# A change to a kernel

A Trainium2 kernel in raw Bass. Each change is traced through the code before it is run; then its result is given, and at the end why.

## The inputs

From the reference program:

~~~python
kernel_name = 'mk_metaformer_d1_conv_nhwc256_r2_f0bee3'
~~~

The reference program's inputs, by name, type and shape:

~~~text
x: float32 [4, 56, 56, 128]
L0_conv_w_reduce: float32 [128, 32]
L0_conv_gamma: float32 [32]
L0_conv_beta: float32 [32]
L0_conv_mean: float32 [32]
L0_conv_var: float32 [32]
L0_conv_w_span: float32 [32, 784]
L0_conv_b_span: float32 [784]
L0_ffn_gate_w: float32 [128, 8]
L0_ffn_gate_b: float32 [8]
L0_ffn_W1: float32 [8, 128, 256]
L0_ffn_b1: float32 [8, 256]
L0_ffn_W2: float32 [8, 256, 128]
L0_ffn_b2: float32 [8, 128]
~~~

## The kernel

This version passes the check below. Parts that the changes do not touch are left out, as marked.

~~~python
from contextlib import ExitStack
import concourse.bass as bass
from concourse import mybir
F32 = mybir.dt.float32
F32R = mybir.dt.float32r
U32 = mybir.dt.uint32
ALU = mybir.AluOpType
ACT = mybir.ActivationFunctionType
AX = mybir.AxisListType
def metaformer_kernel(nc, x, w_reduce, gamma, beta, mean, var, w_span, b_span,
                      gate_w, gate_b, W1, b1, W2, b2, out):
    B, H, W, C = x.shape
    CR = w_reduce.shape[1]
    E = gate_w.shape[1]
    HID = W1.shape[2]
    K = 7
    PAD = K // 2
    G = w_span.shape[1] // (K * K)
    CG = C // G
    assert B == 4 and C == 128 and CR == 32 and HID == 2 * 128
    T = 2 * W
    R = 4
    N = R * T
    QN = H // R
    STEPS = 2 * R
    assert STEPS == E
    WP = W + 2 * PAD
    HP = H + 2 * PAD
    JS = [(0, 4), (4, 3)]
    FOLDS = [2, 2]
    ROWC = K * C
    KR = 3 * CR + 2
    LN1_EPS, LN2_EPS, BN_EPS = 1e-6, 1e-5, 1e-3
    def group(q, bo, d):
        return q + (bo + d) // 2, (bo + d) % 2
    def exists(q):
        return not isinstance(q, int) or 0 <= q < QN
    def some(value):
        return not isinstance(value, int) or value > 0
    ctx = ExitStack()
    with ctx:
        def sb(name, shape, dt=F32):
            return ctx.enter_context(nc.sbuf_tensor(name, shape, dt))
        def bank(name):
            return ctx.enter_context(nc.psum_tensor(name, [128, 512], F32))
        def sem(name):
            return ctx.enter_context(nc.semaphore(name))
        ident = sb("ident", [128, 128])
        minus_half = sb("minus_half", [128, R])
        wred3 = sb("wred3", [128, 3 * CR])
        bn_in = sb("bn_in", [3 * CR, 4])
        bn_ve = sb("bn_ve", [3 * CR, 1])
        bn_rs = sb("bn_rs", [3 * CR, 1])
        bn_scale = sb("bn_scale", [3 * CR, 1])
        bn_ms = sb("bn_ms", [3 * CR, 1])
        bn_bias = sb("bn_bias", [3 * CR, 1])
        wk = sb("wk", [KR, K * K * G], F32R)
        wk_lo = sb("wk_lo", [KR, K * K * G], F32R)
        w1_hi = sb("w1_hi", [128, E * HID], F32R)
        w1_lo = sb("w1_lo", [128, E * HID], F32R)
        b1_t = sb("b1_t", [128, E * 2])
        w2_t = sb("w2_t", [128, E * 2 * C])
        b2_rows = sb("b2_rows", [R * E, R * C])
        gate_raw = sb("gate_raw", [128, E])
        gate_hi = sb("gate_hi", [128, E], F32R)
        gate_lo = sb("gate_lo", [128, E], F32R)
        gate_bias = sb("gate_bias", [128, R * E])
# ... lines 68 to 81 left out
        prod = [sb(f"prod{i}", [128, JS[i % 2][1] * ROWC]) for i in range(4)]
        convT = sb("convT", [128, N])
        x_res = [sb(f"x_res{i}", [128, R * C]) for i in range(2)]
        t_row = sb("t_row", [128, R * C])
# ... lines 86 to 107 left out
        cw = [sb(f"cw{i}", [128, R * E]) for i in range(2)]
        cwT = sb("cwT", [R * E, T])
        hT = [[sb(f"hT{i}{f}", [128, N]) for f in range(2)] for i in range(2)]
        acc = [sb(f"acc{i}", [128, R * C]) for i in range(2)]
        kg_bank = [bank("kg0"), bank("kg1")]
        conv_bank = bank("conv")
        misc = bank("misc")
        h_bank = [bank("h0"), bank("h1")]
        y_bank = [bank("y0"), bank("y1")]
        consts_in = sem("consts_in")
        wk_row_in = sem("wk_row_in")
        x_in_loaded = [sem(f"x_in_loaded{i}") for i in range(2)]
        stage_loaded = [sem(f"stage_loaded{i}") for i in range(2)]
        x_res_loaded = [sem(f"x_res_loaded{i}") for i in range(2)]
        out_stored = [sem(f"out_stored{i}") for i in range(2)]
        pool_const = sem("pool_const")
        bn_step = sem("bn_step")
        bn_pow = sem("bn_pow")
        bn_ready = sem("bn_ready")
        split_step = sem("split_step")
        wk_lo_ready = sem("wk_lo_ready")
        ln1_step = sem("ln1_step")
        mv1_ready = sem("mv1_ready")
        pow1_done = sem("pow1_done")
        rstd1_ready = sem("rstd1_ready")
# ... lines 133 to 145 left out
        t_done = sem("t_done")
# ... lines 147 to 159 left out
        cw_ready = sem("cw_ready")
        cwT_done = sem("cwT_done")
        cwT_ready = sem("cwT_ready")
        b2_done = sem("b2_done")
        acc_init = sem("acc_init")
        h_ready = sem("h_ready")
        gelu_done = sem("gelu_done")
        y_done = sem("y_done")
        acc_done = sem("acc_done")
        wk_raw = prod[1][0:KR, 0:K * K * G]
        w1_raw = prod[0][:, 0:E * HID]
        N_CONSTS = (3 + 12 + 5) + (2 + R + 2 + 2 + R)
        block = ctx.enter_context(nc.Block())
        def image_rows(dram, row, bo, bi):
            return dram[2 * bo + bi, bass.ds(row, R), :, :].rearrange("h w c -> w h c")
        def half_rows(tile, bi):
            return tile[bi:T:2, :].rearrange("w (h c) -> w h c", c=C)
        def shifted(tile, r, j):
            lo = 2 * (r * WP + 2 * PAD - j)
            return tile[:, lo:lo + T]
        def interior(tile):
            return tile.rearrange("p (r w) -> p r w", w=2 * WP)[:, :, 2 * PAD:2 * PAD + T]
        @block.sync
        def _(sp):
            def at(value):
                return value if isinstance(value, int) else sp.snap(value)
            def load_x(row, bo):
                for bi in range(2):
                    sp.dma_start(half_rows(x_in[bo], bi), image_rows(x, row, bo, bi)).then_inc(x_in_loaded[bo], 16)
            def load_stage(q, bo):
                n = 2 * q + bo
                lo = at((bo * HP + PAD) * C + R * C * q)
                if some(n - 1):
                    sp.wait_ge(xt_done, n - 1)
                sp.dma_start(stage[bo][0:T, :], xn[0:T, bass.ds(lo, R * C)]) \
                    .then_inc(stage_loaded[bo], 16)
            def slot(q, bo):
                ql, bl = group(q, bo, 3)
                qx, bx = group(q, bo, 1)
                if exists(qx):
                    row = at(R * ql)
                    sp.wait_ge(xn_ready, 2 * q + bo + 2)
                if exists(ql):
                    load_x(row, bl)
                if exists(qx):
                    load_stage(qx, bx)
                qp, bp = group(q, bo, -1)
                if exists(qp):
                    n = 2 * qp + bp
                    row = at(R * qp)
                    if some(n - 1):
                        sp.wait_ge(t_done, n - 1)
                    for bi in range(2):
                        sp.dma_start(half_rows(x_res[bp], bi), image_rows(x, row, bp, bi)) \
                            .then_inc(x_res_loaded[bp], 16)
                qo, bo_ = group(q, bo, -3)
                if exists(qo):
                    store(qo, bo_)
            def store(q, bo):
                row = at(R * q)
                sp.wait_ge(acc_done, E * (2 * q + bo + 1))
                for bi in (1, 0):
                    sp.dma_start(image_rows(out, row, bo, bi), half_rows(acc[bo], bi)).then_inc(out_stored[bo], 16)
            load_x(0, 0)
            load_x(0, 1)
            for c in range(3):
                sp.dma_start(wred3[:, c * CR:(c + 1) * CR], w_reduce).then_inc(consts_in, 16)
                for v, a in enumerate((gamma, beta, mean, var)):
                    sp.dma_start(bn_in[c * CR:(c + 1) * CR, v:v + 1], a.rearrange("(p a) -> p a", a=1)) \
                        .then_inc(consts_in, 16)
            for c in range(3):
                sp.dma_start(wk_raw[c * CR:(c + 1) * CR, :], w_span).then_inc(consts_in, 16)
            for c in range(2):
                sp.dma_start(wk_raw[3 * CR + c:3 * CR + c + 1, :], b_span.rearrange("(a n) -> a n", a=1)) \
                    .then_inc(consts_in, 16)
            sp.wait_ge(xn_ready, 1)
            load_x(R, 0)
            load_stage(0, 0)
            sp.wait_ge(wk_lo_ready, 1)
            sp.dma_start(wk[KR - 1:KR, :].bitcast(F32), wk_lo[KR - 1:KR, :].bitcast(F32)).then_inc(wk_row_in, 16)
            for q in range(2):
                slot(q, 0)
                slot(q, 1)
            with sp.Fori(2, QN - 2) as q:
                slot(q, 0)
                slot(q, 1)
            for q in range(QN - 2, QN + 1):
                slot(q, 0)
                slot(q, 1)
            store(QN - 1, 1)
            for bo in range(2):
                sp.wait_ge(out_stored[bo], 32 * QN)
        @block.gpsimd
        def _(pool):
            pool.memset(ident[:, :], 0.0).then_inc(pool_const, 1)
            pool.memset(minus_half[:, :], -0.5).then_inc(pool_const, 1)
            for i in range(2):
                pool.memset(rT[i][:, :].bitcast(F32), 0.0).then_inc(pool_const, 1)
            pool.memset(b2_rows[:, :], 0.0).then_inc(pool_const, 1)
            for bo in range(2):
                for top_row in (0, PAD + H):
                    lo = (bo * HP + top_row) * C
                    pool.memset(xn[0:T, lo:lo + PAD * C], 0.0).then_inc(pool_const, 1)
            pool.wait_ge(pool_const, 9)
            pool.affine_select(out=ident[:, :], in_=ident[:, :], compare_op=ALU.not_equal, fill=1.0, base=0,
                               pattern=[[-1, 128]], channel_multiplier=1).then_inc(pool_const, 1)
            pool.wait_ge(pool_const, 10)
            for i in range(2):
                pool.memset(rT[i][3 * CR:KR, :].bitcast(F32), 1.0).then_inc(pool_const, 1)
            pool.wait_ge(pool_const, 12)
            for e in range(E):
                pool.memset(expert_no[:, e:R * E:E], float(e)).then_inc(pool_const, 1)
            pool.wait_ge(bn_step, 1)
            nc.gpsimd.tensor_tensor(bn_rs[:, :], bn_ve[:, :], minus_half[0:3 * CR, 0:1], ALU.pow).then_inc(bn_pow, 1)
            def rstd(n, ve, nm, rs, nb, mv_ready, pow_done, ready, used):
                pool.wait_ge(mv_ready, 2 * n + 2)
                if some(n):
                    pool.wait_ge(used, n)
                nc.gpsimd.tensor_tensor(rs[0:T, :], ve[0:T, :], minus_half[0:T, :], ALU.pow).then_inc(pow_done, 1)
                pool.wait_ge(pow_done, n + 1)
                nc.gpsimd.tensor_tensor(nb[0:T, :], nm[0:T, :], rs[0:T, :], ALU.mult).then_inc(ready, 1)
            def rstd1(q, bo):
                rstd(2 * q + bo, ve1, nm1, rs1, nb1, mv1_ready, pow1_done, rstd1_ready, xn_ready)
            def feat_lo(q, bo):
                n = 2 * q + bo
                pool.wait_ge(feat_read, 2 * n + 2)
                inside = interior(rT[bo][2 * CR:3 * CR, :])
                nc.gpsimd.tensor_tensor(inside, r_lin[2 * CR:3 * CR, :].rearrange("p (r w) -> p r w", w=T),
                                        inside.bitcast(F32), ALU.subtract).then_inc(feat_ready, 1)
                pool.wait_ge(feat_ready, n + 1)
            def folds(q, bo, u):
# ... lines 291 to 300 left out
            def slot(q, bo):
                for u in range(STEPS):
                    if exists(q):
                        folds(q, bo, u)
                    qp, bp = group(q, bo, -1)
                    if u == 2 and exists(qp):
                        rstd(2 * qp + bp, ve2, nm2, rs2, nb2, mv2_ready, pow2_done, rstd2_ready, tn_ready)
                    ql, bl = group(q, bo, 3)
                    if u == 3 and exists(ql):
                        rstd1(ql, bl)
                    qx, bx = group(q, bo, 1)
                    if u == 4 and exists(qx):
                        pool.wait_ge(folds_done, STEPS * (2 * q + bo) + u + 1)
                        feat_lo(qx, bx)
            for d in range(3):
                rstd1(*group(0, 0, d))
                if d == 0:
                    pool.wait_ge(rstd1_ready, 1)
                    feat_lo(0, 0)
            for q in range(2):
# ... lines 321 to 327 left out
                slot(q, 1)
        @block.scalar
        def _(act):
            act.dma_start(w1_raw.rearrange("p (e h) -> p e h", e=E), W1.rearrange("e d h -> d e h")) \
                .then_inc(consts_in, 16)
            act.dma_start(gate_raw[:, :], gate_w).then_inc(consts_in, 16)
            for r in range(R):
                act.dma_start(gate_bias[0:T, r * E:(r + 1) * E], gate_b.partition_broadcast(T)) \
                    .then_inc(consts_in, 16)
            with nc.allow_non_contiguous_dma(reason="2048 bias values, once"):
                for f in range(2):
                    act.dma_start(b1_t[:, f:2 * E:2], b1[:, f * 128:(f + 1) * 128].rearrange("e p -> p e")) \
                        .then_inc(consts_in, 16)
            for f in range(2):
                act.dma_start(w2_t[:, :].rearrange("p (e f c) -> p e f c", e=E, f=2)[:, :, f, :],
                              W2[:, f * 128:(f + 1) * 128, :].rearrange("e p c -> p e c")).then_inc(consts_in, 16)
            act.wait_ge(pool_const, 9)
            for r in range(R):
                act.dma_start(b2_rows[r * E:(r + 1) * E, r * C:(r + 1) * C], b2).then_inc(consts_in, 16)
            def apply1(q, bo):
                n = 2 * q + bo
                act.wait_ge(rstd1_ready, n + 1)
                for r in range(R):
                    ins = act.activation(xn[0:T, bass.ds((bo * HP + PAD + r) * C + R * C * q, C)],
                                         x_in[bo][0:T, r * C:(r + 1) * C], ACT.Identity,
                                         bias=nb1[0:T, r:r + 1], scale=rs1[0:T, r:r + 1])
                ins.then_inc(xn_ready, 1)
            def take_xnT(q, bo):
                n = 2 * q + bo
                act.wait_ge(xt_done, n + 1)
                if some(n):
                    act.wait_ge(feat_done, n)
                act.activation(xnT[:, :], misc[:, 0:N], ACT.Copy).then_inc(xnT_ready, 1)
            def features(q, bo):
                n = 2 * q + bo
                act.wait_ge(feat_done, n + 1)
                if some(n - 1):
                    act.wait_ge(kg_ready, STEPS * (n - 1))
                if some(n):
                    act.wait_ge(feat_ready, n)
                act.activation(interior(rT[bo][0:3 * CR, :]),
                               misc[0:3 * CR, 0:N].rearrange("p (r w) -> p r w", w=T),
                               ACT.Relu, bias=bn_bias[:, :], scale=bn_scale[:, :]).then_inc(feat_read, 1)
                act.activation(r_lin[2 * CR:3 * CR, :], misc[2 * CR:3 * CR, 0:N], ACT.Relu,
                               bias=bn_bias[2 * CR:3 * CR, :], scale=bn_scale[2 * CR:3 * CR, :]) \
                    .then_inc(feat_read, 1)
# ... lines 374 to 380 left out
            def apply2(q, bo):
                n = 2 * q + bo
                act.wait_ge(rstd2_ready, n + 1)
                if some(n):
                    act.wait_ge(tnT_done, n)
                for r in range(R):
                    ins = act.activation(tn[0:T, r * C:(r + 1) * C], t_row[0:T, r * C:(r + 1) * C], ACT.Identity,
                                         bias=nb2[0:T, r:r + 1], scale=rs2[0:T, r:r + 1])
                ins.then_inc(tn_ready, 1)
            def take_tn_hi(q, bo):
                n = 2 * q + bo
                act.wait_ge(tnT_done, n + 1)
                if some(n - 1):
                    act.wait_ge(h_ready, 2 * E * (n - 1))
                act.activation(tn_hi[bo][:, :], misc[:, 0:N], ACT.Copy).then_inc(tn_hi_ready, 1)
            def exps(q, bo):
                n = 2 * q + bo
                act.wait_ge(shift_ready, n + 1)
                if some(n):
                    act.wait_ge(cw_ready, n)
                act.activation(ex[0:T, :], lshift[0:T, :], ACT.Exp).then_inc(ex_ready, 1)
            def gelus(q, bo, e):
                m = E * (2 * q + bo) + e
                for f in range(2):
                    act.wait_ge(h_ready, 2 * m + f + 1)
                    if some(m - 1):
                        act.wait_ge(y_done, m - 1)
                    act.activation(hT[e % 2][f][:, :], h_bank[f][:, 0:N], ACT.Gelu,
                                   bias=b1_t[:, 2 * e + f:2 * e + f + 1]).then_inc(gelu_done, 1)
            def slot(q, bo):
                for u in range(STEPS):
                    qe, be = group(q, bo, -2)
                    if exists(qe):
                        gelus(qe, be, u)
                    ql, bl = group(q, bo, 3)
                    qx, bx = group(q, bo, 1)
                    qp, bp = group(q, bo, -1)
                    if u == 1 and exists(qx):
                        take_xnT(qx, bx)
                    if u == 1 and exists(qp):
                        take_conv(qp, bp)
                    if u == 3 and exists(qx):
                        features(qx, bx)
                    if u == 3 and exists(qp):
                        apply2(qp, bp)
                    if u == 4 and exists(qp):
                        take_tn_hi(qp, bp)
                    if u == 4 and exists(ql):
                        apply1(ql, bl)
                    if u == 6 and exists(qp):
                        exps(qp, bp)
            for d in range(3):
                apply1(*group(0, 0, d))
                if d == 0:
                    take_xnT(0, 0)
                    act.wait_ge(bn_ready, 2)
                    act.wait_ge(pool_const, 20)
                    features(0, 0)
            act.wait_ge(consts_in, 16 * N_CONSTS)
            for q in range(2):
                slot(q, 0)
                slot(q, 1)
            with act.Fori(2, QN - 2) as q:
                slot(q, 0)
                slot(q, 1)
# ... lines 446 to 449 left out
        def _(dve):
            def moments(n, src, st, both, diff, var_in, sq, ve, nm, eps, step, ready, used):
                for r in range(R):
                    ins = dve.bn_stats(st[0:T, r, :], src[0:T, r * C:(r + 1) * C])
                ins.then_inc(step, 1)
                dve.wait_ge(step, 3 * n + 1)
                nc.vector.tensor_tensor(both[0:T], st[0:T, :, 0:3], st[0:T, :, 3:6], ALU.add)
                nc.vector.tensor_tensor(diff[0:T, :], st[0:T, :, 1], st[0:T, :, 4], ALU.subtract).then_inc(step, 1)
                dve.wait_ge(step, 3 * n + 2)
                if some(n):
# ... lines 460 to 466 left out
            def moments1(q, bo):
                dve.wait_ge(x_in_loaded[bo], 32 * q + 32)
                moments(2 * q + bo, x_in[bo], st1, *mv1, ve1, nm1, LN1_EPS, ln1_step, mv1_ready, rstd1_ready)
            def products(q, bo, u):
                m = STEPS * (2 * q + bo) + u
                r, half = u // 2, u % 2
                jn = JS[half][1]
                if u == 0:
                    qn, _ = group(q, bo, 2)
                    dve.wait_ge(xn_ready, 2 * q + bo + 3 if exists(qn) else 2 * QN)
                dve.wait_ge(kg_ready, m + 1)
                if some(m - 3):
                    dve.wait_ge(conv_done, m - 3)
                xs = xn[0:T, bass.ds((bo * HP + r) * C + R * C * q, ROWC)]
                xs = xs.rearrange("p (a b) -> p a b", b=CG).unsqueeze(1).to_broadcast([T, jn, K * G, CG])
                ks = kg_bank[half][0:T, 0:jn * K * G].rearrange("p (j a) -> p j a", j=jn)
                ks = ks.unsqueeze(3).to_broadcast([T, jn, K * G, CG])
                po = prod[u % 4][0:T, :].rearrange("p (j a b) -> p j a b", j=jn, b=CG)
                nc.vector.tensor_tensor(po, ks, xs, ALU.mult).then_inc(prod_done, 1)
            def add_expert(q, bo, e):
                m = E * (2 * q + bo) + e
                dve.wait_ge(y_done, m + 1)
                if e == 0:
                    dve.wait_ge(acc_init, 2 * q + bo + 1)
                else:
                    dve.wait_ge(acc_done, m)
                for r in range(R):
                    rows = acc[bo][0:T, r * C:(r + 1) * C]
                    ins = dve.scalar_tensor_tensor(out=rows, in0=y_bank[e % 2][0:T, r * C:(r + 1) * C],
                                                   scalar=cw[bo][0:T, r * E + e:r * E + e + 1], in1=rows,
                                                   op0=ALU.mult, op1=ALU.add)
                ins.then_inc(acc_done, 1)
            def start_acc(q, bo):
                n = 2 * q + bo
                dve.wait_ge(b2_done, n + 1)
                dve.wait_ge(t_done, n + 1)
                if some(q):
                    dve.wait_ge(out_stored[bo], 32 * q)
                nc.vector.tensor_tensor(acc[bo][0:T, :], misc[0:T, 0:R * C], t_row[0:T, :], ALU.add) \
                    .then_inc(acc_init, 1)
            def residual(q, bo):
                n = 2 * q + bo
                dve.wait_ge(back_done, n + 1)
                dve.wait_ge(x_res_loaded[bo], 32 * q + 32)
                if some(n):
                    dve.wait_ge(acc_init, n)
                    dve.wait_ge(tn_ready, n)
                nc.vector.tensor_tensor(t_row[0:T, :], misc[0:T, 0:R * C], x_res[bo][0:T, :], ALU.add) \
                    .then_inc(t_done, 1)
                dve.wait_ge(t_done, n + 1)
                moments(n, t_row, st2, *mv2, ve2, nm2, LN2_EPS, ln2_step, mv2_ready, rstd2_ready)
            def take_tn_lo(q, bo):
                dve.wait_ge(tn_hi_ready, 2 * q + bo + 1)
                nc.vector.tensor_tensor(tn_lo[bo][:, :], misc[:, 0:N], tn_hi[bo][:, :].bitcast(F32), ALU.subtract) \
                    .then_inc(tn_lo_ready, 1)
            def per_row(tile):
                return tile[0:T, :].rearrange("p (r e) -> p r e", e=E)
            def spread(tile):
                return tile.to_broadcast([T, R, E])
            SOFT = 9
# ... lines 527 to 538 left out
            def top2_weights(q, bo):
# ... lines 540 to 554 left out
                dve.wait_ge(soft_step, SOFT * n + 7)
                nc.vector.tensor_tensor(eqs[0:T, :], eq0[0:T, :], eq1[0:T, :], ALU.add).then_inc(soft_step, 1)
                nc.vector.tensor_tensor(per_row(exk), per_row(ex), spread(erec[0:T, :].unsqueeze(2)),
                                        ALU.mult).then_inc(soft_step, 1)
                dve.wait_ge(soft_step, SOFT * n + 9)
                nc.vector.tensor_tensor(cw[bo][0:T, :], exk[0:T, :], eqs[0:T, :], ALU.mult).then_inc(cw_ready, 1)
            def take_cwT(q, bo):
                n = 2 * q + bo
                dve.wait_ge(cwT_done, n + 1)
                if some(n):
                    dve.wait_ge(b2_done, n)
                dve.tensor_copy(cwT[:, :], misc[0:R * E, 0:T]).then_inc(cwT_ready, 1)
            def slot(q, bo):
                for u in range(STEPS):
                    if exists(q):
                        products(q, bo, u)
                    qe, be = group(q, bo, -3 if u == 0 else -2)
                    if exists(qe):
                        add_expert(qe, be, (u - 1) % E)
                    qg, bg = group(q, bo, -2)
                    if u == 0 and exists(qg):
                        start_acc(qg, bg)
                    qp, bp = group(q, bo, -1)
                    ql, bl = group(q, bo, 3)
                    if u == 3 and exists(ql):
                        moments1(ql, bl)
                    if not exists(qp):
                        continue
                    if u == 2:
                        residual(qp, bp)
                    if u == 4:
                        take_tn_lo(qp, bp)
                    if u == 5:
                        shift_logits(qp, bp)
                    if u == 6:
                        top2_weights(qp, bp)
                    if u == 7:
                        take_cwT(qp, bp)
            moments1(0, 0)
            dve.wait_ge(consts_in, 16 * N_CONSTS)
            dve.tensor_scalar(bn_ve[:, :], bn_in[:, 3:4], BN_EPS, None, ALU.add).then_inc(bn_step, 1)
            wk_order = wk_raw.rearrange("p (g i j) -> p j i g", g=G, i=K)
            for j in range(K):
                dve.tensor_copy(wk[:, j * K * G:(j + 1) * K * G].rearrange("p (i g) -> p i g", g=G),
                                wk_order[:, j, :, :]).then_inc(split_step, 1)
            dve.wait_ge(split_step, K)
            for j in range(K):
                part = slice(j * K * G, (j + 1) * K * G)
                ins = nc.vector.tensor_tensor(wk_lo[:, part].rearrange("p (i g) -> p i g", g=G), wk_order[:, j, :, :],
                                              wk[:, part].bitcast(F32).rearrange("p (i g) -> p i g", g=G),
                                              ALU.subtract)
            ins.then_inc(wk_lo_ready, 1)
            dve.wait_ge(wk_lo_ready, 1)
            dve.tensor_copy(wk[CR:2 * CR, :], wk_lo[CR:2 * CR, :].bitcast(F32)).then_inc(split_step, 1)
            dve.wait_ge(bn_pow, 1)
            nc.vector.tensor_tensor(bn_scale[:, :], bn_rs[:, :], bn_in[:, 0:1], ALU.mult).then_inc(bn_ready, 1)
            dve.wait_ge(bn_ready, 1)
            nc.vector.tensor_tensor(bn_ms[:, :], bn_scale[:, :], bn_in[:, 2:3], ALU.mult).then_inc(bn_step, 1)
            dve.wait_ge(bn_step, 2)
            nc.vector.tensor_tensor(bn_bias[:, :], bn_in[:, 1:2], bn_ms[:, :], ALU.subtract).then_inc(bn_ready, 1)
            moments1(0, 1)
            dve.tensor_copy(w1_hi[:, :], w1_raw).then_inc(split_step, 1)
            dve.tensor_copy(gate_hi[:, :], gate_raw[:, :]).then_inc(split_step, 1)
            dve.wait_ge(split_step, K + 3)
            nc.vector.tensor_tensor(w1_lo[:, :], w1_raw, w1_hi[:, :].bitcast(F32), ALU.subtract).then_inc(split_step, 1)
            nc.vector.tensor_tensor(gate_lo[:, :], gate_raw[:, :], gate_hi[:, :].bitcast(F32), ALU.subtract) \
                .then_inc(split_step, 1)
            moments1(1, 0)
            dve.wait_ge(split_step, K + 5)
            dve.wait_ge(pool_const, 20)
            for q in range(2):
                slot(q, 0)
                slot(q, 1)
            with dve.Fori(2, QN - 2) as q:
                slot(q, 0)
                slot(q, 1)
            for q in range(QN - 2, QN + 1):
                slot(q, 0)
                slot(q, 1)
            add_expert(QN - 1, 1, E - 1)
        @block.tensor
        def _(pe):
            ident_row = ident[0:T, 0:T]
            def transpose_in(q, bo):
                n = 2 * q + bo
                pe.wait_ge(stage_loaded[bo], 16 * q + 16)
                if some(n):
                    pe.wait_ge(feat_read, 2 * n)
                if some(n - 2):
                    pe.wait_ge(acc_init, n - 2)
                for r in range(R):
                    mm = pe.transpose(misc[:, r * T:(r + 1) * T], stage[bo][0:T, r * C:(r + 1) * C], ident_row)
                mm.then_inc(xt_done, 1)
            def reduce_channels(q, bo):
                n = 2 * q + bo
                pe.wait_ge(xnT_ready, n + 1)
                if some(n - 1):
                    pe.wait_ge(t_done, n - 1)
                pe.matmul(misc[0:3 * CR, 0:N], wred3[:, :], xnT[:, :], start=True, stop=True) \
                    .then_inc(feat_done, 1)
            def kernels(q, bo, u):
                m = STEPS * (2 * q + bo) + u
                r, half = u // 2, u % 2
                if u == 0:
                    pe.wait_ge(feat_ready, 2 * q + bo + 1)
                if some(m - 1):
                    pe.wait_ge(prod_done, m - 1)
                j0, jn = JS[half]
                for j in range(j0, j0 + jn):
                    mm = pe.matmul(kg_bank[half][0:T, (j - j0) * K * G:(j - j0 + 1) * K * G],
                                   shifted(rT[bo], r, j), wk[:, j * K * G:(j + 1) * K * G],
                                   start=True, stop=True)
                mm.then_inc(kg_ready, 1)
# ... lines 668 to 684 left out
            def transpose_back(q, bo):
# ... lines 686 to 688 left out
                if exists(qx):
                    pe.wait_ge(xnT_ready, n + 3)
                else:
                    pe.wait_ge(acc_init, n)
                for r in range(R):
                    mm = pe.transpose(misc[0:T, r * C:(r + 1) * C], convT[:, r * T:(r + 1) * T], ident[:, :])
                mm.then_inc(back_done, 1)
# ... lines 696 to 718 left out
            def expert_bias(q, bo):
                pe.wait_ge(cwT_ready, 2 * q + bo + 1)
                for r in range(R):
                    mm = pe.matmul(misc[0:T, r * C:(r + 1) * C], cwT[:, :], b2_rows[:, r * C:(r + 1) * C],
                                   start=True, stop=True)
                mm.then_inc(b2_done, 1)
            def expert_in(q, bo, e):
                m = E * (2 * q + bo) + e
                if e == 0:
                    pe.wait_ge(tn_lo_ready, 2 * q + bo + 1)
                for f in range(2):
                    if some(m):
                        pe.wait_ge(gelu_done, 2 * m - 1 + f)
                    at = slice(e * HID + f * 128, e * HID + (f + 1) * 128)
                    to = h_bank[f][:, 0:N]
                    pe.matmul(to, w1_hi[:, at], tn_hi[bo][:, :], start=True, stop=False)
                    pe.matmul(to, w1_hi[:, at], tn_lo[bo][:, :], start=False, stop=False)
                    pe.matmul(to, w1_lo[:, at], tn_hi[bo][:, :], start=False, stop=True).then_inc(h_ready, 1)
            def expert_out(q, bo, e):
                m = E * (2 * q + bo) + e
                pe.wait_ge(gelu_done, 2 * m + 2)
                if some(m - 1):
                    pe.wait_ge(acc_done, m - 1)
                for r in range(R):
                    for f in range(2):
                        mm = pe.matmul(y_bank[e % 2][0:T, r * C:(r + 1) * C], hT[e % 2][f][:, r * T:(r + 1) * T],
                                       w2_t[:, (2 * e + f) * C:(2 * e + f + 1) * C], start=(f == 0), stop=(f == 1))
                mm.then_inc(y_done, 1)
            def slot(q, bo):
                qx, bx = group(q, bo, 1)
                qp, bp = group(q, bo, -1)
                qe, be = group(q, bo, -2)
                for u in range(STEPS):
                    qk, bk = (q, bo) if u < STEPS - 1 else (qx, bx)
                    if exists(qk):
                        kernels(qk, bk, (u + 1) % STEPS)
                    if exists(qe):
                        expert_in(qe, be, u)
                    if u == 0 and exists(qe):
                        expert_bias(qe, be)
                    if u == 1 and exists(qx):
                        transpose_in(qx, bx)
                    if u == 2 and exists(qp):
                        transpose_back(qp, bp)
                    if u == 3 and exists(qx):
                        reduce_channels(qx, bx)
                    if u == 4 and exists(qp):
                        transpose_tn(qp, bp)
                    if u == 5 and exists(qp):
                        gate(qp, bp)
                    if u == 7 and exists(qp):
                        transpose_cw(qp, bp)
                    qc, bc = (qp, bp) if u < 2 else (q, bo)
                    if exists(qc):
                        gather_taps(qc, bc, (u - 2) % STEPS)
                    if exists(qe):
                        expert_out(qe, be, u)
            pe.wait_ge(pool_const, 20)
            pe.wait_ge(consts_in, 16 * N_CONSTS)
            transpose_in(0, 0)
            reduce_channels(0, 0)
            pe.wait_ge(split_step, K + 5)
            pe.wait_ge(wk_row_in, 16)
            kernels(0, 0, 0)
            for q in range(2):
                slot(q, 0)
                slot(q, 1)
            with pe.Fori(2, QN - 2) as q:
                slot(q, 0)
                slot(q, 1)
# ... lines 789 to 791 left out
_INS = ['x', 'L0_conv_w_reduce', 'L0_conv_gamma', 'L0_conv_beta', 'L0_conv_mean', 'L0_conv_var', 'L0_conv_w_span',
        'L0_conv_b_span', 'L0_ffn_gate_w', 'L0_ffn_gate_b', 'L0_ffn_W1', 'L0_ffn_b1', 'L0_ffn_W2', 'L0_ffn_b2']
_OUTS = [((4, 56, 56, 128), 'float32')]
def kernel(**inputs):
# ... lines 796 to 801 left out
    for name in _INS:
        a = _np.ascontiguousarray(inputs[name])
        arrays[f"in_{name}_dram"] = a
        args.append(nc.dram_tensor(f"in_{name}_dram", a.shape, _mybir.dt.from_np(a.dtype), kind="ExternalInput").ap())
    for i, (shape, dtype) in enumerate(_OUTS):
        dt = _mybir.dt.from_np(_np.dtype(dtype))
        args.append(nc.dram_tensor(f"out_{i}_dram", shape, dt, kind="ExternalOutput").ap())
# ... lines 809 to 813 left out
~~~

## The check

Each version is built for the chip and then run in the instruction-level simulator with its race detector on. The run must end, and the outputs must be finite and agree with the reference within bounds. A version can fail by a data race, a semaphore race, a deadlock, NaN or inf, wrong values, a read of memory that it has not written, or a refusal by the build. The simulator fills memory that was never written with NaN and refuses most reads of bytes that still belong to an earlier tile.

## Change 1, to the kernel above

~~~diff
--- before.py
+++ after.py
@@ -31,8 +31,12 @@
     ROWC = K * C
     KR = 3 * CR + 2
     LN1_EPS, LN2_EPS, BN_EPS = 1e-6, 1e-5, 1e-3
+    LAG_IN, LAG_OUT, LAG_ADD = 13, 14, 15
     def group(q, bo, d):
         return q + (bo + d) // 2, (bo + d) % 2
+    def expert_at(q, bo, u, lag):
+        d, e = divmod(u - lag, STEPS)
+        return (*group(q, bo, d), e)
     def exists(q):
         return not isinstance(q, int) or 0 <= q < QN
     def some(value):
@@ -48,6 +52,7 @@
         ident = sb("ident", [128, 128])
         minus_half = sb("minus_half", [128, R])
         wred3 = sb("wred3", [128, 3 * CR])
+        bn_rows = sb("bn_rows", [4, 3 * CR])
         bn_in = sb("bn_in", [3 * CR, 4])
         bn_ve = sb("bn_ve", [3 * CR, 1])
         bn_rs = sb("bn_rs", [3 * CR, 1])
@@ -56,6 +61,7 @@
         bn_bias = sb("bn_bias", [3 * CR, 1])
         wk = sb("wk", [KR, K * K * G], F32R)
         wk_lo = sb("wk_lo", [KR, K * K * G], F32R)
+        w1_raw = sb("w1_raw", [128, E * HID])
         w1_hi = sb("w1_hi", [128, E * HID], F32R)
         w1_lo = sb("w1_lo", [128, E * HID], F32R)
         b1_t = sb("b1_t", [128, E * 2])
@@ -114,7 +120,10 @@
         misc = bank("misc")
         h_bank = [bank("h0"), bank("h1")]
         y_bank = [bank("y0"), bank("y1")]
-        consts_in = sem("consts_in")
+        feature_in = sem("feature_in")
+        bn_rows_in = sem("bn_rows_in")
+        bn_turned = sem("bn_turned")
+        expert_in_sb = sem("expert_in_sb")
         wk_row_in = sem("wk_row_in")
         x_in_loaded = [sem(f"x_in_loaded{i}") for i in range(2)]
         stage_loaded = [sem(f"stage_loaded{i}") for i in range(2)]
@@ -126,6 +135,8 @@
         bn_ready = sem("bn_ready")
         split_step = sem("split_step")
         wk_lo_ready = sem("wk_lo_ready")
+        w1_hi_ready = sem("w1_hi_ready")
+        experts_split = sem("experts_split")
         ln1_step = sem("ln1_step")
         mv1_ready = sem("mv1_ready")
         pow1_done = sem("pow1_done")
@@ -161,14 +172,15 @@
         cwT_done = sem("cwT_done")
         cwT_ready = sem("cwT_ready")
         b2_done = sem("b2_done")
-        acc_init = sem("acc_init")
+        b2_added = sem("b2_added")
         h_ready = sem("h_ready")
         gelu_done = sem("gelu_done")
         y_done = sem("y_done")
+        y_weighed = sem("y_weighed")
         acc_done = sem("acc_done")
         wk_raw = prod[1][0:KR, 0:K * K * G]
-        w1_raw = prod[0][:, 0:E * HID]
-        N_CONSTS = (3 + 12 + 5) + (2 + R + 2 + 2 + R)
+        N_FEATURE = 3 + 1 + 1
+        N_EXPERT = 3 + 2 + 2 + R
         block = ctx.enter_context(nc.Block())
         def image_rows(dram, row, bo, bi):
             return dram[2 * bo + bi, bass.ds(row, R), :, :].rearrange("h w c -> w h c")
@@ -212,31 +224,45 @@
                     for bi in range(2):
                         sp.dma_start(half_rows(x_res[bp], bi), image_rows(x, row, bp, bi)) \
                             .then_inc(x_res_loaded[bp], 16)
-                qo, bo_ = group(q, bo, -3)
+                qo, bo_ = group(q, bo, -2)
                 if exists(qo):
                     store(qo, bo_)
+            def load_weights():
+                sp.dma_start(w1_raw[:, :].rearrange("p (e h) -> p e h", e=E), W1.rearrange("e d h -> d e h")) \
+                    .then_inc(expert_in_sb, 16)
+                sp.dma_start(gate_raw[:, :], gate_w).then_inc(expert_in_sb, 16)
+                sp.dma_start(gate_bias[0:T, :].rearrange("p (r e) -> p r e", e=E),
+                             gate_b.partition_broadcast(T).unsqueeze(1).to_broadcast([T, R, E])) \
+                    .then_inc(expert_in_sb, 16)
+                with nc.allow_non_contiguous_dma(reason="2048 bias values, once"):
+                    for f in range(2):
+                        sp.dma_start(b1_t[:, f:2 * E:2], b1[:, f * 128:(f + 1) * 128].rearrange("e p -> p e")) \
+                            .then_inc(expert_in_sb, 16)
+                for f in range(2):
+                    sp.dma_start(w2_t[:, :].rearrange("p (e f c) -> p e f c", e=E, f=2)[:, :, f, :],
+                                 W2[:, f * 128:(f + 1) * 128, :].rearrange("e p c -> p e c")) \
+                        .then_inc(expert_in_sb, 16)
+                sp.wait_ge(pool_const, 9)
+                for r in range(R):
+                    sp.dma_start(b2_rows[r * E:(r + 1) * E, r * C:(r + 1) * C], b2).then_inc(expert_in_sb, 16)
             def store(q, bo):
                 row = at(R * q)
                 sp.wait_ge(acc_done, E * (2 * q + bo + 1))
                 for bi in (1, 0):
                     sp.dma_start(image_rows(out, row, bo, bi), half_rows(acc[bo], bi)).then_inc(out_stored[bo], 16)
             load_x(0, 0)
+            for a in range(3):
+                sp.dma_start(wk_raw[a * CR:(a + 1) * CR, :], w_span).then_inc(feature_in, 16)
+            sp.dma_start(wk_raw[3 * CR:KR, :], b_span.partition_broadcast(2)).then_inc(feature_in, 16)
+            sp.dma_start(wred3[:, :].rearrange("p (a d) -> p a d", a=3),
+                         w_reduce.unsqueeze(1).to_broadcast([128, 3, CR])).then_inc(feature_in, 16)
             load_x(0, 1)
-            for c in range(3):
-                sp.dma_start(wred3[:, c * CR:(c + 1) * CR], w_reduce).then_inc(consts_in, 16)
-                for v, a in enumerate((gamma, beta, mean, var)):
-                    sp.dma_start(bn_in[c * CR:(c + 1) * CR, v:v + 1], a.rearrange("(p a) -> p a", a=1)) \
-                        .then_inc(consts_in, 16)
-            for c in range(3):
-                sp.dma_start(wk_raw[c * CR:(c + 1) * CR, :], w_span).then_inc(consts_in, 16)
-            for c in range(2):
-                sp.dma_start(wk_raw[3 * CR + c:3 * CR + c + 1, :], b_span.rearrange("(a n) -> a n", a=1)) \
-                    .then_inc(consts_in, 16)
             sp.wait_ge(xn_ready, 1)
             load_x(R, 0)
             load_stage(0, 0)
             sp.wait_ge(wk_lo_ready, 1)
             sp.dma_start(wk[KR - 1:KR, :].bitcast(F32), wk_lo[KR - 1:KR, :].bitcast(F32)).then_inc(wk_row_in, 16)
+            load_weights()
             for q in range(2):
                 slot(q, 0)
                 slot(q, 1)
@@ -246,7 +272,6 @@
             for q in range(QN - 2, QN + 1):
                 slot(q, 0)
                 slot(q, 1)
-            store(QN - 1, 1)
             for bo in range(2):
                 sp.wait_ge(out_stored[bo], 32 * QN)
         @block.gpsimd
@@ -269,7 +294,7 @@
             pool.wait_ge(pool_const, 12)
             for e in range(E):
                 pool.memset(expert_no[:, e:R * E:E], float(e)).then_inc(pool_const, 1)
-            pool.wait_ge(bn_step, 1)
+            pool.wait_ge(bn_step, 2)
             nc.gpsimd.tensor_tensor(bn_rs[:, :], bn_ve[:, :], minus_half[0:3 * CR, 0:1], ALU.pow).then_inc(bn_pow, 1)
             def rstd(n, ve, nm, rs, nb, mv_ready, pow_done, ready, used):
                 pool.wait_ge(mv_ready, 2 * n + 2)
@@ -328,22 +353,9 @@
                 slot(q, 1)
         @block.scalar
         def _(act):
-            act.dma_start(w1_raw.rearrange("p (e h) -> p e h", e=E), W1.rearrange("e d h -> d e h")) \
-                .then_inc(consts_in, 16)
-            act.dma_start(gate_raw[:, :], gate_w).then_inc(consts_in, 16)
-            for r in range(R):
-                act.dma_start(gate_bias[0:T, r * E:(r + 1) * E], gate_b.partition_broadcast(T)) \
-                    .then_inc(consts_in, 16)
-            with nc.allow_non_contiguous_dma(reason="2048 bias values, once"):
-                for f in range(2):
-                    act.dma_start(b1_t[:, f:2 * E:2], b1[:, f * 128:(f + 1) * 128].rearrange("e p -> p e")) \
-                        .then_inc(consts_in, 16)
-            for f in range(2):
-                act.dma_start(w2_t[:, :].rearrange("p (e f c) -> p e f c", e=E, f=2)[:, :, f, :],
-                              W2[:, f * 128:(f + 1) * 128, :].rearrange("e p c -> p e c")).then_inc(consts_in, 16)
-            act.wait_ge(pool_const, 9)
-            for r in range(R):
-                act.dma_start(b2_rows[r * E:(r + 1) * E, r * C:(r + 1) * C], b2).then_inc(consts_in, 16)
+            for v, a in enumerate((gamma, beta, mean, var)):
+                act.dma_start(bn_rows[v:v + 1, :].rearrange("o (a d) -> o a d", a=3),
+                              a.unsqueeze(0).unsqueeze(0).to_broadcast([1, 3, CR])).then_inc(bn_rows_in, 16)
             def apply1(q, bo):
                 n = 2 * q + bo
                 act.wait_ge(rstd1_ready, n + 1)
@@ -399,6 +411,15 @@
                 if some(n):
                     act.wait_ge(cw_ready, n)
                 act.activation(ex[0:T, :], lshift[0:T, :], ACT.Exp).then_inc(ex_ready, 1)
+            def weigh(q, bo, e):
+                m = E * (2 * q + bo) + e
+                act.wait_ge(y_done, m + 1)
+                if e == 0:
+                    act.wait_ge(cw_ready, 2 * q + bo + 1)
+                for r in range(R):
+                    rows = y_bank[e % 2][0:T, r * C:(r + 1) * C]
+                    ins = act.activation(rows, rows, ACT.Copy, scale=cw[bo][0:T, r * E + e:r * E + e + 1])
+                ins.then_inc(y_weighed, 1)
             def gelus(q, bo, e):
                 m = E * (2 * q + bo) + e
                 for f in range(2):
@@ -409,12 +430,17 @@
                                    bias=b1_t[:, 2 * e + f:2 * e + f + 1]).then_inc(gelu_done, 1)
             def slot(q, bo):
                 for u in range(STEPS):
-                    qe, be = group(q, bo, -2)
-                    if exists(qe):
-                        gelus(qe, be, u)
                     ql, bl = group(q, bo, 3)
                     qx, bx = group(q, bo, 1)
                     qp, bp = group(q, bo, -1)
+                    if u == 6 and exists(qp):
+                        exps(qp, bp)
+                    qe, be, e = expert_at(q, bo, u, LAG_IN)
+                    if exists(qe):
+                        gelus(qe, be, e)
+                    qe, be, e = expert_at(q, bo, u, LAG_ADD)
+                    if exists(qe):
+                        weigh(qe, be, e)
                     if u == 1 and exists(qx):
                         take_xnT(qx, bx)
                     if u == 1 and exists(qp):
@@ -427,8 +453,6 @@
                         take_tn_hi(qp, bp)
                     if u == 4 and exists(ql):
                         apply1(ql, bl)
-                    if u == 6 and exists(qp):
-                        exps(qp, bp)
             for d in range(3):
                 apply1(*group(0, 0, d))
                 if d == 0:
@@ -436,10 +460,12 @@
                     act.wait_ge(bn_ready, 2)
                     act.wait_ge(pool_const, 20)
                     features(0, 0)
-            act.wait_ge(consts_in, 16 * N_CONSTS)
-            for q in range(2):
-                slot(q, 0)
-                slot(q, 1)
+            slot(0, 0)
+            act.wait_ge(expert_in_sb, 16 * N_EXPERT)
+            act.activation(w1_hi[:, :], w1_raw[:, :], ACT.Copy).then_inc(w1_hi_ready, 1)
+            slot(0, 1)
+            slot(1, 0)
+            slot(1, 1)
             with act.Fori(2, QN - 2) as q:
                 slot(q, 0)
                 slot(q, 1)
@@ -485,31 +511,29 @@
                 nc.vector.tensor_tensor(po, ks, xs, ALU.mult).then_inc(prod_done, 1)
             def add_expert(q, bo, e):
                 m = E * (2 * q + bo) + e
-                dve.wait_ge(y_done, m + 1)
+                dve.wait_ge(y_weighed, m + 1)
+                if e == 0 and some(q):
+                    dve.wait_ge(out_stored[bo], 32 * q)
                 if e == 0:
-                    dve.wait_ge(acc_init, 2 * q + bo + 1)
+                    dve.wait_ge(t_done, 2 * q + bo + 1)
                 else:
                     dve.wait_ge(acc_done, m)
-                for r in range(R):
-                    rows = acc[bo][0:T, r * C:(r + 1) * C]
-                    ins = dve.scalar_tensor_tensor(out=rows, in0=y_bank[e % 2][0:T, r * C:(r + 1) * C],
-                                                   scalar=cw[bo][0:T, r * E + e:r * E + e + 1], in1=rows,
-                                                   op0=ALU.mult, op1=ALU.add)
-                ins.then_inc(acc_done, 1)
-            def start_acc(q, bo):
+                if e == 2:
+                    dve.wait_ge(b2_added, 2 * q + bo + 1)
+                nc.vector.tensor_tensor(acc[bo][0:T, :], y_bank[e % 2][0:T, :],
+                                        (t_row if e == 0 else acc[bo])[0:T, :], ALU.add).then_inc(acc_done, 1)
+            def add_b2(q, bo):
                 n = 2 * q + bo
                 dve.wait_ge(b2_done, n + 1)
-                dve.wait_ge(t_done, n + 1)
-                if some(q):
-                    dve.wait_ge(out_stored[bo], 32 * q)
-                nc.vector.tensor_tensor(acc[bo][0:T, :], misc[0:T, 0:R * C], t_row[0:T, :], ALU.add) \
-                    .then_inc(acc_init, 1)
+                dve.wait_ge(acc_done, E * n + 2)
+                nc.vector.tensor_tensor(acc[bo][0:T, :], misc[0:T, 0:R * C], acc[bo][0:T, :], ALU.add) \
+                    .then_inc(b2_added, 1)
             def residual(q, bo):
                 n = 2 * q + bo
                 dve.wait_ge(back_done, n + 1)
                 dve.wait_ge(x_res_loaded[bo], 32 * q + 32)
                 if some(n):
-                    dve.wait_ge(acc_init, n)
+                    dve.wait_ge(acc_done, E * (n - 1) + 1)
                     dve.wait_ge(tn_ready, n)
                 nc.vector.tensor_tensor(t_row[0:T, :], misc[0:T, 0:R * C], x_res[bo][0:T, :], ALU.add) \
                     .then_inc(t_done, 1)
@@ -568,12 +592,12 @@
                 for u in range(STEPS):
                     if exists(q):
                         products(q, bo, u)
-                    qe, be = group(q, bo, -3 if u == 0 else -2)
+                    qe, be, e = expert_at(q, bo, u, LAG_ADD)
                     if exists(qe):
-                        add_expert(qe, be, (u - 1) % E)
+                        add_expert(qe, be, e)
                     qg, bg = group(q, bo, -2)
                     if u == 0 and exists(qg):
-                        start_acc(qg, bg)
+                        add_b2(qg, bg)
                     qp, bp = group(q, bo, -1)
                     ql, bl = group(q, bo, 3)
                     if u == 3 and exists(ql):
@@ -591,8 +615,11 @@
                     if u == 7:
                         take_cwT(qp, bp)
             moments1(0, 0)
-            dve.wait_ge(consts_in, 16 * N_CONSTS)
+            dve.wait_ge(bn_turned, 1)
+            dve.tensor_copy(bn_in[:, :], kg_bank[1][0:3 * CR, 0:4]).then_inc(bn_step, 1)
+            dve.wait_ge(bn_step, 1)
             dve.tensor_scalar(bn_ve[:, :], bn_in[:, 3:4], BN_EPS, None, ALU.add).then_inc(bn_step, 1)
+            dve.wait_ge(feature_in, 16 * N_FEATURE)
             wk_order = wk_raw.rearrange("p (g i j) -> p j i g", g=G, i=K)
             for j in range(K):
                 dve.tensor_copy(wk[:, j * K * G:(j + 1) * K * G].rearrange("p (i g) -> p i g", g=G),
@@ -610,28 +637,30 @@
             nc.vector.tensor_tensor(bn_scale[:, :], bn_rs[:, :], bn_in[:, 0:1], ALU.mult).then_inc(bn_ready, 1)
             dve.wait_ge(bn_ready, 1)
             nc.vector.tensor_tensor(bn_ms[:, :], bn_scale[:, :], bn_in[:, 2:3], ALU.mult).then_inc(bn_step, 1)
-            dve.wait_ge(bn_step, 2)
+            dve.wait_ge(bn_step, 3)
             nc.vector.tensor_tensor(bn_bias[:, :], bn_in[:, 1:2], bn_ms[:, :], ALU.subtract).then_inc(bn_ready, 1)
             moments1(0, 1)
-            dve.tensor_copy(w1_hi[:, :], w1_raw).then_inc(split_step, 1)
+            moments1(1, 0)
+            dve.wait_ge(split_step, K + 1)
+            dve.wait_ge(pool_const, 20)
+            slot(0, 0)
+            dve.wait_ge(expert_in_sb, 16 * N_EXPERT)
             dve.tensor_copy(gate_hi[:, :], gate_raw[:, :]).then_inc(split_step, 1)
-            dve.wait_ge(split_step, K + 3)
-            nc.vector.tensor_tensor(w1_lo[:, :], w1_raw, w1_hi[:, :].bitcast(F32), ALU.subtract).then_inc(split_step, 1)
+            dve.wait_ge(w1_hi_ready, 1)
+            nc.vector.tensor_tensor(w1_lo[:, :], w1_raw[:, :], w1_hi[:, :].bitcast(F32), ALU.subtract) \
+                .then_inc(experts_split, 1)
+            dve.wait_ge(split_step, K + 2)
             nc.vector.tensor_tensor(gate_lo[:, :], gate_raw[:, :], gate_hi[:, :].bitcast(F32), ALU.subtract) \
-                .then_inc(split_step, 1)
-            moments1(1, 0)
-            dve.wait_ge(split_step, K + 5)
-            dve.wait_ge(pool_const, 20)
-            for q in range(2):
-                slot(q, 0)
-                slot(q, 1)
+                .then_inc(experts_split, 1)
+            slot(0, 1)
+            slot(1, 0)
+            slot(1, 1)
             with dve.Fori(2, QN - 2) as q:
                 slot(q, 0)
                 slot(q, 1)
             for q in range(QN - 2, QN + 1):
                 slot(q, 0)
                 slot(q, 1)
-            add_expert(QN - 1, 1, E - 1)
         @block.tensor
         def _(pe):
             ident_row = ident[0:T, 0:T]
@@ -641,7 +670,7 @@
                 if some(n):
                     pe.wait_ge(feat_read, 2 * n)
                 if some(n - 2):
-                    pe.wait_ge(acc_init, n - 2)
+                    pe.wait_ge(b2_added, n - 2)
                 for r in range(R):
                     mm = pe.transpose(misc[:, r * T:(r + 1) * T], stage[bo][0:T, r * C:(r + 1) * C], ident_row)
                 mm.then_inc(xt_done, 1)
@@ -689,7 +718,7 @@
                 if exists(qx):
                     pe.wait_ge(xnT_ready, n + 3)
                 else:
-                    pe.wait_ge(acc_init, n)
+                    pe.wait_ge(b2_added, n)
                 for r in range(R):
                     mm = pe.transpose(misc[0:T, r * C:(r + 1) * C], convT[:, r * T:(r + 1) * T], ident[:, :])
                 mm.then_inc(back_done, 1)
@@ -747,15 +776,16 @@
             def slot(q, bo):
                 qx, bx = group(q, bo, 1)
                 qp, bp = group(q, bo, -1)
-                qe, be = group(q, bo, -2)
+                qg, bg = group(q, bo, -2)
                 for u in range(STEPS):
                     qk, bk = (q, bo) if u < STEPS - 1 else (qx, bx)
                     if exists(qk):
                         kernels(qk, bk, (u + 1) % STEPS)
+                    qe, be, e = expert_at(q, bo, u, LAG_IN)
                     if exists(qe):
-                        expert_in(qe, be, u)
-                    if u == 0 and exists(qe):
-                        expert_bias(qe, be)
+                        expert_in(qe, be, e)
+                    if u == 0 and exists(qg):
+                        expert_bias(qg, bg)
                     if u == 1 and exists(qx):
                         transpose_in(qx, bx)
                     if u == 2 and exists(qp):
@@ -771,18 +801,24 @@
                     qc, bc = (qp, bp) if u < 2 else (q, bo)
                     if exists(qc):
                         gather_taps(qc, bc, (u - 2) % STEPS)
+                    qe, be, e = expert_at(q, bo, u, LAG_OUT)
                     if exists(qe):
-                        expert_out(qe, be, u)
+                        expert_out(qe, be, e)
             pe.wait_ge(pool_const, 20)
-            pe.wait_ge(consts_in, 16 * N_CONSTS)
+            pe.wait_ge(bn_rows_in, 16 * 4)
+            pe.transpose(kg_bank[1][0:3 * CR, 0:4], bn_rows[:, :], ident[0:4, 0:4]).then_inc(bn_turned, 1)
             transpose_in(0, 0)
+            pe.wait_ge(feature_in, 16 * N_FEATURE)
             reduce_channels(0, 0)
-            pe.wait_ge(split_step, K + 5)
+            pe.wait_ge(split_step, K + 1)
             pe.wait_ge(wk_row_in, 16)
             kernels(0, 0, 0)
-            for q in range(2):
-                slot(q, 0)
-                slot(q, 1)
+            slot(0, 0)
+            pe.wait_ge(expert_in_sb, 16 * N_EXPERT)
+            pe.wait_ge(experts_split, 2)
+            slot(0, 1)
+            slot(1, 0)
+            slot(1, 1)
             with pe.Fori(2, QN - 2) as q:
                 slot(q, 0)
                 slot(q, 1)
~~~

### Trace

1. Hunks in order.
 - Helpers: `LAG_IN, LAG_OUT, LAG_ADD = 13, 14, 15` and `expert_at`.
 - SBUF: new `bn_rows` [4,96] and own `w1_raw` [128,2048], formerly in `prod[0]`.
 - Semaphores: `consts_in` becomes `feature_in`, `bn_rows_in`, `expert_in_sb`; new `bn_turned`, `w1_hi_ready`, `experts_split`, `y_weighed`; `acc_init` becomes `b2_added`.
 - SP: store at lag -2, `load_weights`, feature loads, last store removed.
 - Pool: `bn_step` 2.
 - ACT: `bn_rows` loads, `weigh`, `exps` moved to the head of u=6, `w1_hi` copy.
 - DVE: `add_expert` rewritten, `add_b2`, residual wait, new prologue.
 - PE: waits renamed, a transpose into `kg_bank[1]`, shifted experts, new prologue.

2. Sizes: W=56, T=112, R=4, QN=14, N=448, STEPS=E=8. Slots s=0..29, groups n=0..27. By `divmod(u - lag, 8)`, expert_in e0 of group s-1 falls at u=5 and e3 of s-2 at u=0. expert_out e0 is at u=6, and add e0 at u=7. Add e1 of s-2 is at u=0 and e7 at u=6. In global steps, expert m is in at m+13, out at m+14, and weighed and added at m+15.

3. Do the last trips cover everything? Group 27 has add e0 at slot 28 u=7 and e7 at slot 29 u=6; the range ends at q=14, bo=1, which is slot 29. Store of group 27 is in SP slot 29. Slot 29 u=7 asks for group 28, q=14, rejected by `exists`. With the new lags both removed tail calls are surplus. In `Fori(2, 12)` the smallest expert q is 1.

4. Load counts. `N_FEATURE` = 5: three `wk_raw`, one `b_span`, one `wred3`. `N_EXPERT` = 11: w1, gate_raw, gate_bias, two b1, two w2, four b2. `bn_rows_in` gets four, and PE waits 64. The views match: [1,3,32] for `bn_rows`, [128,3,32] for `wred3`, [112,4,8] for `gate_bias`, [2, K*K*G] for the bias rows. Each wait asks for the full total, as the Trainium skill's DMA page requires.

5. Batch-norm vectors. Each row of `bn_rows` is loaded on partition v, then transposed from [4,96] to `kg_bank[1][0:96, 0:4]` against the 4x4 identity; `pool_const` 20 covers the identity. DVE copies to `bn_in` (bn_step 1), waits 1, writes `bn_ve` (2), and Pool waits 2; `bn_ms` gives 3, and DVE waits 3. Could kernels(0,0,1), whose m-1 is 0 and so has no `prod_done` wait, overwrite bank kg1 under the copy? PE first waits `split_step, K + 1`, raised by DVE after its own `wait_ge(bn_step, 1)`; that orders it.

6. Start-up cycle? PE needs 20 Pool constants, all issued before Pool blocks on `bn_step`. DVE reaches `bn_turned` after moments1(0,0), which needs only x. Pool then computes pow and rstd1(0); ACT applies; SP stages; PE, past its bn transpose, runs transpose_in. `reduce_channels` waits `xnT_ready` and `feature_in`, issued by SP before its first wait. ACT features waits `bn_ready` 2, which DVE reaches through `bn_pow`. The chain is acyclic.

7. `split_step`: 7 copies, then the `wk[CR:2*CR]` copy makes 8 = K+1, and gate_hi 9 = K+2. `w1_hi` is written by ACT, `w1_lo` waits `w1_hi_ready`, and PE waits `experts_split` 2. Does slot 0 touch expert weights? All expert, gate and bias calls there name group -1 or -2. ACT, DVE and PE each wait `expert_in_sb` before slot 1, and SP issues these loads before its own slot 0. The b2 rows follow `sp.wait_ge(pool_const, 9)`, after the zero fill.

8. `wk_raw` still aliases `prod[1]`. DVE's `wait_ge(wk_lo_ready, 1)` ends its reads before products u=1. `w1_raw` is no longer aliased, so products in slot 0 cannot destroy it. SBUF grows by 8192 + 384 bytes per partition; the total cannot be formed because tile declarations are left out.

9. `weigh` reads and writes `y_bank[e % 2][0:T]` in fp32 on ACT, which may read and write PSUM with 4-byte elements. Its scale is a [112,1] SBUF operand, a form the ScalarE page allows. It waits `y_done` m+1. DVE waits `y_weighed` m+1 and reads 512 columns, all written. PE's rewrite of the bank for m waits `acc_done` m-1, which implies add m-2 and hence weigh m-2. For m=0 and 1 the banks are fresh. No two engines overlap on a bank.

10. `cw[bo]` now has an ACT reader. weigh(n,e0) waits `cw_ready` n+1. Does top2_weights(n) overwrite it while group n-2 is still read? It runs on DVE at slot n+1 u=6, after DVE add(n-2,e7) at slot n u=6 waited for that weigh.

11. acc: e0 writes y + `t_row` after `t_done` n+1 and `out_stored` 32*q. e1 waits `acc_done` 8n+1. `add_b2` waits 8n+2 and runs directly after e1 in DVE order at u=0. e2 waits `b2_added` n+1. The store needs 8(n+1), so it includes the bias. The sum is t_row + bias + eight weighted terms, as before. residual(n) waits `acc_done` 8(n-1)+1, meaning e0 of n-1 has read `t_row`.

12. misc bank: expert_bias(s-2) at u=0; transpose_in(s+1) waits `b2_added` s-1, so groups through s-2 are read. At slot 28, transpose_back(27) waits `b2_added` 27, covering group 26. Slot 29's bias is the last use. The unseen parts of gate, transpose_tn and transpose_cw are not judged.

13. Steady-state deadlock? ACT at u=0 runs gelus e3 against expert_in e3, which PE issues before its bias; then weigh e1 needs only PE u=7 of the prior slot. So `b2_added` arrives before PE u=1 needs it. At u=5 expert_in e0 needs `tn_lo_ready` from DVE u=4. At u=6 `exps` comes first: it needs DVE u=5, whose add e6 needs ACT u=5, and PE's gate at u=5; neither needs ACT u=6. top2 then yields `cw_ready` for weigh e0 at u=7, which follows gelus e2, fed by expert_in e2 ahead of transpose_cw. No edge points forward.

14. Remaining reuses. `hT` is rewritten after `y_done` m-1; `h_bank` after `gelu_done` 2m-1+f. `tn_hi[bo]` is rewritten at slot n+1 after `h_ready` 16(n-1), while group n-2's last input is at slot n u=4. SP slot s stores s-2 after its loads, waiting for DVE slot s u=6; those adds use loads already issued in slot s, so SP is not part of a cycle. add e0 of n at slot n+1 u=7 needs the store of n-2 in SP slot n, which is earlier.

15. Weighing: no fault follows from the printed lines. The riskiest new access is the in-place ACT scaling of `y_bank` beside PE and DVE, closed by `y_weighed` and by PE's `acc_done` m-1. Remaining doubt lies in the unseen space total and left-out waits. The forecast is a pass.

Verdict before the run: it passes the check (chance of passing: 85 in 100).

### Result

The version passed the check.

## Why change 1 passed

A near version failed with a data race:

~~~text
RaceCondition: Single-core race (core 0)
READ(acc0) without proper synchronization with prior op WRITE(acc0) which is DVE instruction #124, but this READ is only synchronized with DVE instructions through #123.
Prior Instruction I-2487 : DVE TensorTensor wait:S[acc_done]>=2 out=[dt.float32@acc0_set:[[512, 112], [1, 512]]] in=[dt.float32@misc_set:[[512, 112], [1, 512]], dt.float32@acc0_set:[[512, 112], [1, 512]]] op=AluOpType.add  update:S[b2_added]++1
[cut]
~~~

From that version to this one:

~~~diff
--- before.py
+++ after.py
@@ -519,5 +519,5 @@
                 else:
                     dve.wait_ge(acc_done, m)
-                if e == E - 1:
+                if e == 2:
                     dve.wait_ge(b2_added, 2 * q + bo + 1)
                 nc.vector.tensor_tensor(acc[bo][0:T, :], y_bank[e % 2][0:T, :],
~~~

The e=2 add of `add_expert` could lose its order after the add of `add_b2` on `acc[bo]`, because two semaphores track one buffer. For group n, `add_b2` waits `acc_done` for 8n+2, rewrites `acc[bo]` and increments only `b2_added`. The e=2 add waits `dve.wait_ge(acc_done, m)`, and m is also 8n+2. The e=1 add already meets that value, so it says nothing about the bias add. The line `if e == 2:` with `dve.wait_ge(b2_added, 2 * q + bo + 1)` closes the gap. Adds e=3 to e=7 inherit the order through `acc_done`.

The near version held that wait back to `if e == E - 1:`. Its message names the unsynchronised write as I-2487, with `acc_done>=2` and an update of `b2_added`. That is `add_b2` for group 0, DVE instruction #124. The reader was covered only through #123. The message cuts off the reader's own instruction; it is likely the e=2 add.

The deciding rule is in the message and in the VectorE page: queue order on one engine does not make a read after a write safe. The page also measured that one intervening DVE op removed the stale read. `products` stands between the two adds in most slots, but slots (14, 0) and (14, 1) have none. The near version on a chip is not run.

The trace in hindsight. The forecast was right. Step 11 decided it: it lists `add_b2` at `acc_done` 8n+2 and "e2 waits `b2_added` n+1", which is the wait the near version moved. It did not say that 8n+2 is also the e=2 add's own `acc_done` value. Step 15 called the `y_bank` scaling the riskiest access, while the near run failed on `acc0`. The pass settles, for the simulator and the build, the space total that step 8 could not form and the left-out waits that step 12 did not judge. Step 13's order uses the position of `gate` and `shift_logits` calls, whose bodies are left out.

To carry over. When an extra in-place update of an accumulator signals its own semaphore, check that the very next reader of that buffer waits on that semaphore, even on the same VectorE queue. A wait value on the old counter that was met before the update proves nothing.
